# Layer 0 edge pass: degree counted from the destination one-hot through the vector accumulator and carried through the window-sum path, replacing the bf16 one-hot copy and its four matmuls

A Trainium2 kernel in raw Bass, reviewed for correctness before it was run.

## The reference

~~~python
import numpy as np
import jax
import jax.numpy as jnp
def _softmax(x, axis=-1):
    return jax.nn.softmax(x, axis=axis)
def _gelu(x):
    return jax.nn.gelu(x, approximate=True)
def _silu(x):
    return jax.nn.silu(x)
def _sigmoid(x):
    return jax.nn.sigmoid(x)
def _layernorm(x, axis=-1, eps=1e-05):
    m = jnp.mean(x, axis=axis, keepdims=True)
    v = jnp.var(x, axis=axis, keepdims=True)
    return (x - m) / jnp.sqrt(v + eps)
def _scatter_add(tgt, idx, src, axis=0):
    return tgt.at[idx].add(src)
def _segment_sum(src, seg, n):
    return jax.ops.segment_sum(src, seg, n)
kernel_name = 'mk_gnn_resnorm_d2_gnn_r8_48f0ff'
def setup_inputs(seed: int=0):
    np.random.seed(seed)
    _w = jnp.asarray
    def _rec_inputs():
        import jax
        import jax.numpy as jnp
        _gk = jax.random.key(seed)
        x = -0.000202 + 1 * jax.random.normal(jax.random.fold_in(_gk, 1), (6250, 128), jnp.float32)
        _s = jax.random.randint(jax.random.fold_in(_gk, 2), (100000,), 0, 6250, jnp.int32)
        _d = jax.random.randint(jax.random.fold_in(_gk, 3), (100000,), 0, 6250, jnp.int32)
        _loop = jnp.arange(6250, dtype=jnp.int32)
        src = jnp.concatenate([_s, _d, _loop])
        dst = jnp.concatenate([_d, _s, _loop])
        _o = jnp.argsort(dst, stable=True)
        src = src[_o]
        dst = dst[_o]
        edge_attr_64 = -7.08334e-05 + 0.999895 * jax.random.normal(jax.random.fold_in(_gk, 12), (206250, 64), jnp.float32)
        return (x, src, dst, edge_attr_64)
    x, src, dst, edge_attr_64 = _rec_inputs()
    def _L0_gnn_setup():
        import jax, jax.numpy as jnp
        import numpy as np
        N_NODES = 6250
        N_EDGES = 75000
        IN_DIM = 128
        EDGE_DIM = 64
        OUT_DIM = 128
        AVG_D_LOG = 2.5
        EPS = 1e-05
        POST_IN = (4 * 3 + 1) * IN_DIM
        key = jax.random.key(seed)
        ks = jax.random.split(key, 10)
        node_feat = jax.random.normal(ks[0], (N_NODES, IN_DIM), dtype=jnp.float32)
        edge_feat = jax.random.normal(ks[1], (N_EDGES, EDGE_DIM), dtype=jnp.float32)
        src = jax.random.randint(ks[2], (N_EDGES,), 0, N_NODES, dtype=jnp.int32)
        dst = jax.random.randint(ks[3], (N_EDGES,), 0, N_NODES, dtype=jnp.int32)
        pre_in = 2 * IN_DIM + EDGE_DIM
        W_pre = jax.random.normal(ks[4], (pre_in, IN_DIM), dtype=jnp.float32) / np.sqrt(pre_in)
        b_pre = jnp.zeros((IN_DIM,), dtype=jnp.float32)
        W_post1 = jax.random.normal(ks[5], (POST_IN, OUT_DIM), dtype=jnp.float32) / np.sqrt(POST_IN)
        b_post1 = jnp.zeros((OUT_DIM,), dtype=jnp.float32)
        W_post2 = jax.random.normal(ks[6], (OUT_DIM, OUT_DIM), dtype=jnp.float32) / np.sqrt(OUT_DIM)
        b_post2 = jnp.zeros((OUT_DIM,), dtype=jnp.float32)
        return {'node_feat': node_feat, 'edge_feat': edge_feat, 'src': src, 'dst': dst, 'W_pre': W_pre, 'b_pre': b_pre, 'W_post1': W_post1, 'b_post1': b_post1, 'W_post2': W_post2, 'b_post2': b_post2}
    _L0_gnn_all = _L0_gnn_setup()
    _L0_gnn_in = {k: v for k, v in _L0_gnn_all.items() if k in ('W_pre', 'b_pre', 'W_post1', 'b_post1', 'W_post2', 'b_post2')}
    del _L0_gnn_all
    def _L1_gnn_setup():
        import jax, jax.numpy as jnp
        import numpy as np
        N = 6250
        IN_DIM = 128
        OUT_DIM = 128
        HEADS = 2
        EPS = 1e-05
        NEG_SLOPE = 0.2
        def _add_self_loops(edge_index, num_nodes):
            loop = jnp.arange(num_nodes, dtype=edge_index.dtype)
            src = jnp.concatenate([edge_index[0], loop])
            dst = jnp.concatenate([edge_index[1], loop])
            return (src, dst)
        def _layernorm(h, gamma, beta):
            mu = jnp.mean(h, axis=-1, keepdims=True)
            var = jnp.mean(jnp.square(h - mu), axis=-1, keepdims=True)
            return (h - mu) * jax.lax.rsqrt(var + EPS) * gamma + beta
        def _silu(h):
            return h * jax.nn.sigmoid(h)
        def _gcn_conv(x, src, dst, W, b, num_nodes):
            h = x @ W
            deg = jnp.zeros((num_nodes,), h.dtype).at[dst].add(1.0)
            dinv = jnp.where(deg > 0, jax.lax.rsqrt(jnp.maximum(deg, 1.0)), 0.0)
            norm = dinv[src] * dinv[dst]
            msg = h[src] * norm[:, None]
            out = jnp.zeros((num_nodes, h.shape[1]), h.dtype).at[dst].add(msg)
            return out + b
        def _gat_conv(x, src, dst, W, att_src, att_dst, b, num_nodes, heads):
            C = W.shape[1] // heads
            h = (x @ W).reshape(num_nodes, heads, C)
            a_src = jnp.sum(h * att_src, axis=-1)
            a_dst = jnp.sum(h * att_dst, axis=-1)
            e = a_src[src] + a_dst[dst]
            e = jnp.where(e > 0, e, NEG_SLOPE * e)
            m = jax.ops.segment_max(e, dst, num_segments=num_nodes)
            ex = jnp.exp(e - m[dst])
            den = jax.ops.segment_sum(ex, dst, num_segments=num_nodes)
            alpha = ex / den[dst]
            msg = h[src] * alpha[:, :, None]
            out = jnp.zeros((num_nodes, heads, C), h.dtype).at[dst].add(msg)
            return jnp.mean(out, axis=1) + b
        key = jax.random.key(seed)
        ks = jax.random.split(key, 9)
        x = jax.random.normal(ks[0], (N, IN_DIM), dtype=jnp.float32)
        edge_index = jax.random.randint(ks[1], (2, 100000), 0, N, dtype=jnp.int64)
        s = 1.0 / np.sqrt(IN_DIM)
        gcn_w = jax.random.uniform(ks[2], (IN_DIM, OUT_DIM), jnp.float32, -s, s)
        gcn_b = jnp.zeros((OUT_DIM,), jnp.float32)
        so = 1.0 / np.sqrt(OUT_DIM)
        gat_w = jax.random.uniform(ks[3], (OUT_DIM, HEADS * OUT_DIM), jnp.float32, -so, so)
        att_src = jax.random.uniform(ks[4], (HEADS, OUT_DIM), jnp.float32, -so, so)
        att_dst = jax.random.uniform(ks[5], (HEADS, OUT_DIM), jnp.float32, -so, so)
        gat_b = jnp.zeros((OUT_DIM,), jnp.float32)
        ln_gamma = jnp.ones((OUT_DIM,), jnp.float32)
        ln_beta = jnp.zeros((OUT_DIM,), jnp.float32)
        return dict(x=x, edge_index=edge_index, gcn_w=gcn_w, gcn_b=gcn_b, gat_w=gat_w, att_src=att_src, att_dst=att_dst, gat_b=gat_b, ln_gamma=ln_gamma, ln_beta=ln_beta)
    _L1_gnn_all = _L1_gnn_setup()
    _L1_gnn_in = {k: v for k, v in _L1_gnn_all.items() if k in ('gcn_w', 'gcn_b', 'gat_w', 'att_src', 'att_dst', 'gat_b', 'ln_gamma', 'ln_beta')}
    del _L1_gnn_all
    return {'x': x, 'src': src, 'dst': dst, 'edge_attr_64': edge_attr_64, 'L0_gnn_W_pre': _L0_gnn_in['W_pre'], 'L0_gnn_b_pre': _L0_gnn_in['b_pre'], 'L0_gnn_W_post1': _L0_gnn_in['W_post1'], 'L0_gnn_b_post1': _L0_gnn_in['b_post1'], 'L0_gnn_W_post2': _L0_gnn_in['W_post2'], 'L0_gnn_b_post2': _L0_gnn_in['b_post2'], 'L1_gnn_gcn_w': _L1_gnn_in['gcn_w'], 'L1_gnn_gcn_b': _L1_gnn_in['gcn_b'], 'L1_gnn_gat_w': _L1_gnn_in['gat_w'], 'L1_gnn_att_src': _L1_gnn_in['att_src'], 'L1_gnn_att_dst': _L1_gnn_in['att_dst'], 'L1_gnn_gat_b': _L1_gnn_in['gat_b'], 'L1_gnn_ln_gamma': _L1_gnn_in['ln_gamma'], 'L1_gnn_ln_beta': _L1_gnn_in['ln_beta']}
def reference(x, src, dst, edge_attr_64, L0_gnn_W_pre, L0_gnn_b_pre, L0_gnn_W_post1, L0_gnn_b_post1, L0_gnn_W_post2, L0_gnn_b_post2, L1_gnn_gcn_w, L1_gnn_gcn_b, L1_gnn_gat_w, L1_gnn_att_src, L1_gnn_att_dst, L1_gnn_gat_b, L1_gnn_ln_gamma, L1_gnn_ln_beta):
    import jax
    import jax.numpy as jnp
    def _L0_gnn_ref(node_feat, edge_feat, src, dst, W_pre, b_pre, W_post1, b_post1, W_post2, b_post2):
        import jax, jax.numpy as jnp
        import numpy as np
        N_NODES = 6250
        N_EDGES = 75000
        IN_DIM = 128
        EDGE_DIM = 64
        OUT_DIM = 128
        AVG_D_LOG = 2.5
        EPS = 1e-05
        POST_IN = (4 * 3 + 1) * IN_DIM
        N = node_feat.shape[0]
        z2 = jnp.concatenate([node_feat[src], node_feat[dst], edge_feat], axis=-1)
        e = jax.nn.relu(z2 @ W_pre + b_pre)
        deg = jax.ops.segment_sum(jnp.ones((e.shape[0],), e.dtype), dst, num_segments=N)
        safe_deg = jnp.maximum(deg, 1.0)[:, None]
        s = jax.ops.segment_sum(e, dst, num_segments=N)
        mean = s / safe_deg
        mean_sq = jax.ops.segment_sum(e * e, dst, num_segments=N) / safe_deg
        var = jax.nn.relu(mean_sq - mean * mean)
        std = jnp.sqrt(var + EPS)
        mx = jax.ops.segment_max(e, dst, num_segments=N)
        mn = jax.ops.segment_min(e, dst, num_segments=N)
        has_edges = (deg > 0)[:, None]
        mean = jnp.where(has_edges, mean, 0.0)
        mx = jnp.where(has_edges, mx, 0.0)
        mn = jnp.where(has_edges, mn, 0.0)
        std = jnp.where(has_edges, std, 0.0)
        agg = jnp.concatenate([mean, mx, mn, std], axis=-1)
        logd = jnp.log(deg + 1.0)[:, None]
        amp = agg * (logd / AVG_D_LOG)
        att = agg * jnp.where(deg[:, None] > 0, AVG_D_LOG / jnp.maximum(logd, EPS), 0.0)
        h_agg = jnp.concatenate([agg, amp, att], axis=-1)
        h = jnp.concatenate([node_feat, h_agg], axis=-1)
        h = jax.nn.relu(h @ W_post1 + b_post1)
        h = h @ W_post2 + b_post2
        return h + node_feat
    def _L1_gnn_ref(x, edge_index, gcn_w, gcn_b, gat_w, att_src, att_dst, gat_b, ln_gamma, ln_beta):
        import jax, jax.numpy as jnp
        import numpy as np
        N = 6250
        IN_DIM = 128
        OUT_DIM = 128
        HEADS = 2
        EPS = 1e-05
        NEG_SLOPE = 0.2
        def _add_self_loops(edge_index, num_nodes):
            loop = jnp.arange(num_nodes, dtype=edge_index.dtype)
            src = jnp.concatenate([edge_index[0], loop])
            dst = jnp.concatenate([edge_index[1], loop])
            return (src, dst)
        def _layernorm(h, gamma, beta):
            mu = jnp.mean(h, axis=-1, keepdims=True)
            var = jnp.mean(jnp.square(h - mu), axis=-1, keepdims=True)
            return (h - mu) * jax.lax.rsqrt(var + EPS) * gamma + beta
        def _silu(h):
            return h * jax.nn.sigmoid(h)
        def _gcn_conv(x, src, dst, W, b, num_nodes):
            h = x @ W
            deg = jnp.zeros((num_nodes,), h.dtype).at[dst].add(1.0)
            dinv = jnp.where(deg > 0, jax.lax.rsqrt(jnp.maximum(deg, 1.0)), 0.0)
            norm = dinv[src] * dinv[dst]
            msg = h[src] * norm[:, None]
            out = jnp.zeros((num_nodes, h.shape[1]), h.dtype).at[dst].add(msg)
            return out + b
        def _gat_conv(x, src, dst, W, att_src, att_dst, b, num_nodes, heads):
            C = W.shape[1] // heads
            h = (x @ W).reshape(num_nodes, heads, C)
            a_src = jnp.sum(h * att_src, axis=-1)
            a_dst = jnp.sum(h * att_dst, axis=-1)
            e = a_src[src] + a_dst[dst]
            e = jnp.where(e > 0, e, NEG_SLOPE * e)
            m = jax.ops.segment_max(e, dst, num_segments=num_nodes)
            ex = jnp.exp(e - m[dst])
            den = jax.ops.segment_sum(ex, dst, num_segments=num_nodes)
            alpha = ex / den[dst]
            msg = h[src] * alpha[:, :, None]
            out = jnp.zeros((num_nodes, heads, C), h.dtype).at[dst].add(msg)
            return jnp.mean(out, axis=1) + b
        num_nodes = x.shape[0]
        src, dst = _add_self_loops(edge_index, num_nodes)
        h = _gcn_conv(x, src, dst, gcn_w, gcn_b, num_nodes)
        h = _silu(_layernorm(h, ln_gamma, ln_beta))
        h = _gat_conv(h, src, dst, gat_w, att_src, att_dst, gat_b, num_nodes, HEADS)
        h = _silu(_layernorm(h, ln_gamma, ln_beta))
        return h
    edge_index = jnp.stack([src, dst])
    x = _layernorm(x + _L0_gnn_ref(x, edge_attr_64, src, dst, L0_gnn_W_pre, L0_gnn_b_pre, L0_gnn_W_post1, L0_gnn_b_post1, L0_gnn_W_post2, L0_gnn_b_post2), axis=-1)
    x = _layernorm(x + _L1_gnn_ref(x, edge_index, L1_gnn_gcn_w, L1_gnn_gcn_b, L1_gnn_gat_w, L1_gnn_att_src, L1_gnn_att_dst, L1_gnn_gat_b, L1_gnn_ln_gamma, L1_gnn_ln_beta), axis=-1)
    return x
_drawn_inputs = setup_inputs
def setup_inputs(seed=0):
    import zlib
    import numpy as np
    out = dict(_drawn_inputs(seed))
    spreads = {'L0_gnn_b_pre': (0.0, 0.1),
     'L0_gnn_b_post1': (0.0, 0.1),
     'L0_gnn_b_post2': (0.0, 0.1),
     'L1_gnn_gcn_b': (0.0, 0.1),
     'L1_gnn_gat_b': (0.0, 0.1),
     'L1_gnn_ln_gamma': (1.0, 0.2),
     'L1_gnn_ln_beta': (0.0, 0.1)}
    factors = {'L1_gnn_att_src': 8.0, 'L1_gnn_att_dst': 8.0}
    for name, (base, spread) in spreads.items():
        noise = np.random.default_rng([zlib.crc32(name.encode()), seed]).standard_normal(out[name].shape)
        drawn = base * np.exp(spread * noise) if base else spread * noise
        out[name] = jnp.asarray(drawn.astype(out[name].dtype))
    for name, factor in factors.items():
        out[name] = (out[name] * factor).astype(out[name].dtype)
    return out
~~~

## The kernel before

This version passed the check below.

Parts that the change does not touch are left out, as marked.

~~~python
from contextlib import ExitStack
import concourse.bass as bass
from concourse import mybir
F32 = mybir.dt.float32
BF16 = mybir.dt.bfloat16
F16 = mybir.dt.float16
I32 = mybir.dt.int32
ALU = mybir.AluOpType
ACT = mybir.ActivationFunctionType
ds = bass.ds
N = 6250
E = 206250
NP = 6400
NB = NP // 128
CH = 512
NPR = (E + 2 * CH - 1) // (2 * CH)
NCH = 2 * NPR
EP = NCH * CH
COLS = EP // 128
W = 32
WB0 = 64
TMAX = 816
TJ = (TMAX + 127) // 128
TP = TJ * 128
TK = 2 * TMAX + 24
TLESS = 64
BIG = 1.0e30
EPS = 1e-5
WD = 6
DW = 30
DB = WD * DW
ND = 23
NW = ND * DW
JB = 6
JF = 4
JN = JF + (ND - 1) * JB
RUN = 256
NR = (NW + 127) // 128
FAR = 2.0 ** 22
KW = 64 + W
GROUPS = [(g * 512, min(512, NP - g * 512)) for g in range((NP + 511) // 512)]
class Entry:
# ... lines 43 to 48 left out
    def uses(self, m, n=0):
        return (self.i + (self.o + m * (1 + n))) // m
    def first(self, m):
        return isinstance(self.i, int) and self.i + self.o < m
def pipeline(eng, T, U, D, stages):
    for i in range(D):
        for lag, f in stages:
# ... lines 56 to 76 left out
def build(nc, d, out, upto=99):
    with ExitStack() as top:
        def sem(name):
            return top.enter_context(nc.semaphore(name))
        def sbt(stack, name, shape, dt=F32):
            return stack.enter_context(nc.sbuf_tensor(name, shape, dt))
        def pst(stack, name, shape, dt=F32):
            return stack.enter_context(nc.psum_tensor(name, shape, dt))
        def dram(name, shape, dt=F32):
            return nc.dram_tensor(name, shape, dt).ap()
        Atab = dram("Atab", [NP, 128])
        Btab = dram("Btab", [NP, 128])
        MM = dram("MM", [2, EP], BF16)
        MD = dram("MD", [NCH, 128, 12], I32)
        DF = dram("DF", [EP])
        TBI = dram("TBI", [2 * TP], I32)
        TBF = dram("TBF", [TP], F32)
        X1D = dram("X1D", [NP, 128])
        XS = dram("XS", [NP, 128])
        RPD = dram("RPD", [NP])
        VL = dram("VL", [EP + 384, 2])
        WTD = dram("WTD", [2, NR * 128])
        TAB = dram("TAB", [NP, 130])
        ADT = dram("ADT", [NP, 2])
        DQ = dram("DQ", [3, NP])
        DEG = dram("DEG", [NP])
# ... lines 103 to 115 left out
        with ExitStack() as ph:
# ... lines 117 to 180 left out
            def _(e):
                e.memset(ident[:, :], 0.0).then_inc(p_c, 1)
                e.wait_ge(p_c, 1)
                e.affine_select(out=ident[:, :], in_=ident[:, :], compare_op=ALU.not_equal, fill=1.0,
                                base=0, pattern=[[-1, 128]], channel_multiplier=1).then_inc(p_c, 1)
                e.memset(ones[:, :], 1.0).then_inc(p_c, 1)
                e.memset(onesb[:, :], 1.0).then_inc(p_c, 1)
                e.iota(iotaW[:, :], pattern=[[1, WB0]], base=0, channel_multiplier=0,
                       allow_small_or_imprecise_dtypes=True).then_inc(p_c, 1)
                e.iota(cols[:, 5:6], pattern=[[0, 1]], base=0, channel_multiplier=1,
                       allow_small_or_imprecise_dtypes=True).then_inc(p_c, 1)
                e.iota(iotaC[:, :], pattern=[[1, NPR]], base=0, channel_multiplier=0,
                       allow_small_or_imprecise_dtypes=True).then_inc(p_c, 1)
                e.iota(tcol[:, :], pattern=[[128, TJ]], base=0, channel_multiplier=1,
                       allow_small_or_imprecise_dtypes=True).then_inc(p_c, 1)
                e.iota(odd[:, :], pattern=[[0, 1]], base=0, channel_multiplier=1).then_inc(p_c, 1)
                e.memset(bpre[:, :], 0.0).then_inc(p_c, 1)
# ... lines 198 to 203 left out
                e.wait_ge(p_tab, 2)
                e.dma_start(TBI.rearrange("(k j p) -> p k j", k=2, p=128), tabi[:, :, :], allow_slow_non_contiguous=True).then_inc(p_fin, 16)
                e.dma_start(TBF.rearrange("(j p) -> p j", p=128), tabf[:, 1, :], allow_slow_non_contiguous=True).then_inc(p_fin, 16)
                e.wait_ge(p_fin, 80)
                e.dma_start(tb[0:1, 0:2 * TMAX].rearrange("a (k n) -> a k n", k=2), TBI.rearrange("(a k n) -> a k n", a=1, k=2)[:, :, 0:TMAX]).then_inc(p_fin, 16)
                e.dma_start(baseF[:, 0:TMAX], TBF[0:TMAX].partition_broadcast(128)).then_inc(p_fin, 16)
                e.wait_ge(p_fin, 112)
            @blk.tensor
            def _(e):
                e.wait_ge(p_in, 48)
                e.wait_ge(p_c, 3)
                for b in range(NB):
# ... lines 216 to 221 left out
                    e.matmul(t[:, 128:256], xb, wsd[:, 1, :], start=True, stop=False)
                    e.matmul(t[:, 128:256], ones[:, :], bpre[:, :], start=False, stop=True).then_inc(p_mm, 1)
                    if b == 0:
                        e.wait_ge(p_rw, 1)
                        for k in range(2):
                            n = (NPR, NCH)[k]
                            e.matmul(pb[k][:, 0:n], ones[0:1, :], rows[0:1, k, 0:n],
                                     start=True, stop=True).then_inc(p_bc, 1)
            @blk.scalar
            def _(e):
                for k in range(2):
                    e.dma_start(rowi[0:1, k, 0:NCH],
                                d["lin"][1:1 + EP].rearrange("(a c b) -> a c b", a=1, b=CH)[:, :, k * (CH - 1)],
                                allow_slow_non_contiguous=True).then_inc(p_row, 16)
                def chunks(g):
                    n = min(128, NCH - g * 128)
# ... lines 238 to 242 left out
                for b in range(NB):
                    g = b // 5
                    e.wait_ge(p_mm, b + 1)
                    if b % 5 == 0 and g >= 2:
                        e.wait_ge(p_out[g % 2], 32 * (g // 2))
                    e.copy(stg[:, g % 2, b % 5, :], pw[b % 4][:, 0:256]).then_inc(p_ev, 1)
                for g in range(4):
                    n = min(128, NCH - g * 128)
# ... lines 251 to 263 left out
            def _(e):
                ch = Chain(e, p_d)
                R = lambda k: rows[0:1, k, 0:NCH]
# ... lines 267 to 275 left out
                Q = lambda k: rows[0:1, k, 0:NPR]
# ... lines 277 to 387 left out
def wait(e, s, v):
    if not isinstance(v, int) or v > 0:
        e.wait_ge(s, v)
def keep(e, regs, j, b):
# ... lines 392 to 395 left out
def wait_sync(e, s, v, pad):
    e.wait_ge(s, v)
    e.sem_inc(pad, 1)
def load_T(e, tb, k):
    return e.value_load(tb[0:1, TK + k:TK + k + 1], min_val=NCH - TLESS, max_val=TMAX - TLESS) + TLESS
def chunk_of(e, tb, j):
    return e.value_load(tb[0:1, ds(j.at(), 1)], min_val=0, max_val=NCH - 1)
def pair_of(e, tb, j):
    return e.value_load(tb[0:1, ds(j.at(), 1)], min_val=0, max_val=NCH - 2)
def wait_pair(e, s, j, n):
    if j.o % 2 == 0:
        e.wait_ge(s[j.slot(4) // 2], n * j.uses(4))
def base_of(e, tb, j):
    return e.value_load(tb[0:1, ds(j.at() + TMAX, 1)], min_val=0, max_val=N)
def phase_l0(nc, d, v):
    sbt, pst = v["sbt"], v["pst"]
    used = []
    def sem(name):
        used.append(nc.alloc_semaphore(name=name))
        return used[-1]
    acc, baseF, tb = v["acc"], v["baseF"], v["tb"]
    ident, iotaW, nid, onesb = v["ident"], v["iotaW"], v["nid"], v["onesb"]
    Atab, Btab, MM, MD, DF = v["Atab"], v["Btab"], v["MM"], v["MD"], v["DF"]
    with ExitStack() as ph:
        ms = sbt(ph, "ms", [128, 4, 4], I32)
        md = sbt(ph, "md", [128, 4, 8], I32)
        ZR = sbt(ph, "ZR", [128, 4, CH])
        WB = sbt(ph, "WB", [128, 4, 128])
        dstb = tb[:, :].bitcast(F32).rearrange("p (a n) -> p a n", a=4)
        mm2 = sbt(ph, "mm2", [128, 2, 2, 2 * CH], BF16)
        G = sbt(ph, "G", [128, 4, 4, 128])
        EE = sbt(ph, "EE", [128, 4, 2, CH])
        oh = sbt(ph, "oh", [128, 4, 8, W])
        ohb = sbt(ph, "ohb", [128, 4, 4, W], BF16)
        ST = sbt(ph, "ST", [128, 2, 2, CH])
        BS = sbt(ph, "BS", [128, 2, 2, CH])
        SN = sbt(ph, "SN", [128, 2, 2, 128])
        I2 = sbt(ph, "I2", [128, 2, W])
        Z = pst(ph, "Z", [128, CH])
        ET = [pst(ph, f"ET{k}", [128, CH]) for k in range(2)]
        SS = pst(ph, "SS", [128, 512])
        SX = pst(ph, "SX", [128, 512])
        BK = [pst(ph, f"BK{k}", [128, CH]) for k in range(2)]
        TT = pst(ph, "TT", [128, 512])
        S1v = [TT[:, q * W:q * W + 6 * W].rearrange("p (a n) -> p a n", a=3)[:, :, 0:W] for q in range(2)]
        S2v = [TT[:, (3 - q) * W:(7 - q) * W].rearrange("p (a n) -> p a n", a=2)[:, :, 0:W] for q in range(2)]
        l_we = sem("l_we")
        l_ms = [sem(f"l_ms{k}") for k in range(2)]
        l_md = [sem(f"l_md{k}") for k in range(2)]
        l_in = [sem(f"l_in{k}") for k in range(2)]
        l_db = [sem(f"l_db{k}") for k in range(2)]
        l_m = [sem(f"l_m{k}") for k in range(2)]
        l_g = [v["sem"](f"l_g{k}") for k in range(4)]
        s_zr = sem("l_zr")
        s_oh = sem("l_oh")
        s_p1 = sem("l_p1")
        s_d2 = sem("l_d2")
        s_r = sem("l_r")
        s_a1 = sem("l_a1")
        s_p2 = sem("l_p2")
        s_p2t = sem("l_p2t")
        s_e1 = sem("l_e1")
        s_t1 = sem("l_t1")
        s_d3 = sem("l_d3")
        s_p3 = [sem(f"l_p3{a}") for a in range(2)]
        s_a2 = [sem(f"l_a2{a}") for a in range(2)]
        s_sq = sem("l_sq")
        s_p4 = sem("l_p4")
        s_e2 = sem("l_e2")
        s_d4a = sem("l_d4a")
        s_d4b = sem("l_d4b")
        s_i = sem("l_i")
        s_pool = v["s_pool"]
        s_pad = v["s_pad"]
        s_sync = v["s_sync"]
        blk = ph.enter_context(nc.Block())
        U, D = 4, 8
        @blk.sync
        def _(e):
            for k in range(4):
                e.dma_start(WB[0:64, k, :], d["wpre"][256:320, :]).then_inc(l_we, 16)
            T = load_T(e, tb, 0)
            regs = [e.alloc_register(f"l_chunk{k}") for k in range(4)]
            def loads(j):
# ... lines 480 to 483 left out
                bases = base_of(e, tb, j), base_of(e, tb, o)
                k, e0, done = j.slot(4), c * CH, j.at(-2)
                r = k // 2
                two = slice(k, k + 2)
                if not j.first(4):
                    wait_sync(e, l_g[k], 64 * j.uses(4, -1), s_sync)
                    wait_sync(e, l_g[k + 1], 64 * j.uses(4, -1), s_sync)
                e.dma_start(ms[:, two, :], d["meta"][ds(c, 2), :, 0:4].rearrange("a p s -> p a s")).then_inc(l_ms[r], 16)
                if not j.first(4):
                    wait_sync(e, s_p1, done, s_sync)
                e.dma_start(ZR[0:64, two, :].rearrange("p a n -> p (a n)"), d["eft"][:, ds(e0, 2 * CH)]).then_inc(l_in[r], 16)
                for h in range(2):
                    e.dma_start(WB[64:KW, k + h, :], Btab[ds(bases[h], W), :]).then_inc(l_in[r], 16)
                if not j.first(4):
                    wait_sync(e, s_zr, done, s_sync)
                e.dma_start(dstb[64:KW, two, :].rearrange("p a n -> p (a n)"),
                            DF[ds(e0, 2 * CH)].partition_broadcast(W)).then_inc(l_db[r], 16)
            def load_dst(j):
                if j.o % 2:
                    return
                k = j.slot(4)
                c = e.snap(regs[k], min_val=0, max_val=NCH - 2)
                if not j.first(4):
                    wait_sync(e, s_oh, j.at(-2), s_sync)
                e.dma_start(md[:, k:k + 2, :], MD[ds(c, 2), :, 4:12].rearrange("a p s -> p a s")).then_inc(l_md[k // 2], 16)
            pipeline(e, T, U, D, [(0, loads), (2, load_dst)])
        @blk.gpsimd
        def _(e):
            T = load_T(e, tb, 0)
            def gather(j):
                k = j.slot(4)
                wait_pair(e, l_ms, j, 16)
                if not j.first(4):
                    wait(e, s_d2, j.at(-3))
                e.sem_inc(s_pool, 1)
                for s in range(4):
                    e.indirect_dma_start(G[:, k, s, :], None, Atab,
                                         bass.IndirectOffsetOnAxis(ap=ms[:, k, s:s + 1], axis=0)).then_inc(l_g[k], 16)
            pipeline(e, T, U, D, [(0, gather)])
        @blk.vector
        def _(e):
            e.memset(ST[:, :, :, :], 0.0).then_inc(s_i, 1)
            e.memset(SN[:, :, :, :], 0.0).then_inc(s_i, 1)
            halves = ident[:, :].rearrange("p (a h n) -> p a h n", a=2, h=2)
            e.tensor_tensor(I2[:, :, :], halves[:, :, 0, :], halves[:, :, 1, :], ALU.add).then_inc(s_i, 1)
            e.wait_ge(s_i, 3)
            T = load_T(e, tb, 0)
            def d1(j):
                k = j.slot(4)
                wait_pair(e, l_db, j, 16)
                e.tensor_scalar(ZR[64:KW, k, :], dstb[64:KW, k, :], baseF[64:KW, ds(j.at(), 1)], nid[64:KW, 0:1],
                                ALU.subtract, ALU.is_equal).then_inc(s_zr, 1)
            def d2(j):
                wait(e, s_p1, j.at(1))
                wait(e, l_g[j.slot(4)], 64 * j.uses(4))
                e.tensor_tensor(EE[:, j.slot(4), 1, :], Z[:, :],
                                G[:, j.slot(4), :, :].rearrange("p s f -> p (s f)"), ALU.add).then_inc(s_d2, 1)
            def hot(j):
                k = j.slot(4)
                wait_pair(e, l_md, j, 16)
                if not j.first(4):
                    wait(e, s_p4, j.at(-3))
                e.scalar_tensor_tensor(oh[:, k, :, :], iotaW[:, 0:W].unsqueeze(1).to_broadcast([128, 8, W]),
                                       baseF[:, ds(j.at(), 1)],
                                       md[:, k, :].unsqueeze(2).to_broadcast([128, 8, W]),
                                       ALU.add, ALU.is_equal).then_inc(s_oh, 1)
            def d3(j):
                k, q = j.slot(4), j.slot(2)
                wait(e, s_p2t, j.at(1))
                wait_pair(e, l_m, j, 16)
                if not j.first(1):
                    wait(e, s_d3, j.at())
                e.tensor_tensor_scan(ST[:, q, 0, :], mm2[:, k // 2, 0, ds(k % 2 * CH, CH)], ET[q][:, :], ST[:, 1 - q, 0, CH - 1:CH],
                                     ALU.mult, ALU.max)
                e.tensor_tensor_scan(ST[:, q, 1, :], mm2[:, k // 2, 1, ds(k % 2 * CH, CH)], ET[q][:, :], ST[:, 1 - q, 1, CH - 1:CH],
                                     ALU.max, ALU.min).then_inc(s_d3, 1)
            regs = [e.alloc_register(f"l_base{k}") for k in range(4)]
            def base(j):
                keep(e, regs, j, base_of(e, tb, j))
            def d4(j, S, n, lo, turn, s_out):
                b = kept(e, regs, j)
                wait(e, s_t1, turn)
                if not j.first(1):
                    wait(e, s_out, j.at())
                a = acc[:, lo:lo + n, ds(b, W)]
                e.tensor_tensor(a, a, S, ALU.add).then_inc(s_out, 1)
            def d4a(j):
                d4(j, S1v[j.slot(2)], 3, 0, j.at(1), s_d4a)
            def d4b(j):
                d4(j, S2v[j.slot(2)], 2, 3, j.at(3), s_d4b)
            pipeline(e, T, U, D, [(6, d4a), (8, d4b), (4, base), (2, d2), (0, d1), (3, hot), (4, d3)])
        @blk.scalar
        def _(e):
            T = load_T(e, tb, 0)
            def a1(j):
                q = j.slot(4)
                wait(e, s_d2, j.at(1))
                e.activation(EE[:, q, 0, :], EE[:, q, 1, :], ACT.Relu).then_inc(s_r, 1)
                wait(e, s_r, j.at(1))
                e.activation(EE[:, q, 1, :], EE[:, q, 0, :], ACT.Square).then_inc(s_sq, 1)
            def half(j):
                k = j.slot(4)
                wait(e, s_oh, j.at(1))
                e.copy(ohb[:, k, :, :], oh[:, k, 0:4, :]).then_inc(s_a1, 1)
            def masks(j):
                if j.o % 2:
                    return
                c = pair_of(e, tb, j)
                r = j.slot(4) // 2
                if not j.first(4):
                    wait(e, s_d3, j.at(-2))
                    e.sem_inc(s_pad, 1)
                e.dma_start(mm2[:, r, :, :], MM[:, ds(c * CH, 2 * CH)].partition_broadcast(128)).then_inc(l_m[r], 16)
            def back(j, a):
                q = j.slot(2)
                wait(e, s_p3[a], j.at(1))
                e.copy(BS[:, q, a, :], BK[a][:, :]).then_inc(s_a2[a], 1)
            def a2a(j):
                back(j, 0)
            def a2b(j):
                back(j, 1)
            def e1(j):
                wait(e, s_p2, j.at(1))
                if j.first(1):
                    e.wait_ge(s_i, 3)
                if not j.first(2):
                    wait(e, s_t1, j.at(-1))
                q = j.slot(2)
                p = slice(2 * q * W, (2 * q + 2) * W)
                e.copy(SN[p, q, :, :], SS[p, 0:256].rearrange("p (a n) -> p a n", a=2)).then_inc(s_e1, 1)
            def e2(j):
                wait(e, s_p4, j.at(1))
                wait(e, s_t1, j.at(1))
                q = j.slot(2)
                p = slice(2 * (1 - q) * W, 2 * (2 - q) * W)
                e.copy(SN[p, q, :, :], SX[p, 0:256].rearrange("p (a n) -> p a n", a=2)).then_inc(s_e2, 1)
            pipeline(e, T, U, D, [(5, e1), (2, a1), (2, masks), (3, half), (5, a2a), (5, a2b), (6, e2)])
        @blk.tensor
        def _(e):
            e.wait_ge(l_we, 64)
            e.wait_ge(s_i, 3)
            T = load_T(e, tb, 0)
            def p1(j):
                q, k = j.slot(2), j.slot(4)
                wait(e, s_zr, j.at(1))
                wait_pair(e, l_in, j, 48)
                if not j.first(1):
                    wait(e, s_d2, j.at())
                for s in range(4):
                    mm = e.matmul(Z[:, s * 128:(s + 1) * 128], ZR[0:KW, k, s * 128:(s + 1) * 128], WB[0:KW, k, :],
                                  start=True, stop=True)
                mm.then_inc(s_p1, 1)
            def p2(j):
                q, k = j.slot(2), j.slot(4)
                wait(e, s_sq, j.at(1))
                for s in range(4):
                    mm = e.transpose(ET[q][:, s * 128:(s + 1) * 128], EE[:, k, 0, s * 128:(s + 1) * 128], ident[:, :])
                mm.then_inc(s_p2t, 1)
                wait(e, s_oh, j.at(1))
                for s in range(4):
                    r = 2 * q + s % 2
                    mm = e.matmul(SS[r * W:(r + 1) * W, 0:256], oh[:, k, s, :], EE[:, k, :, s * 128:(s + 1) * 128],
                                  start=(s < 2), stop=(s >= 2))
                mm.then_inc(s_p2, 1)
            def halves(j):
                for a in range(2):
                    t = e.matmul(TT[:, (1 + a) * 2 * W:(2 + a) * 2 * W], SN[:, j.slot(2), a, :],
                                 I2[:, :, :].rearrange("p a n -> p (a n)"), start=True, stop=True)
                return t
            def turn(j):
                wait(e, s_e1, j.at(1))
                wait(e, s_e2, j.at(-1))
                if not j.first(1):
                    wait(e, s_d4a, j.at())
                wait(e, s_d4b, j.at(-2))
                return halves(j)
            def t1(j):
                turn(j)
                wait(e, s_a1, j.at(1))
                for s in range(4):
                    mm = e.matmul(TT[:, W * j.slot(2):W * j.slot(2) + W], onesb[:, :], ohb[:, j.slot(4), s, :], start=(s == 0), stop=(s == 3))
                mm.then_inc(s_t1, 1)
            def t2(j):
                if j.o >= -2:
                    wait(e, s_e2, j.at(1))
                    wait(e, s_d4a, T)
                    wait(e, s_d4b, j.at())
                    halves(j).then_inc(s_t1, 1)
            def p3(j, a):
                q = j.slot(2)
                if a == 0:
                    wait(e, s_d3, j.at(1))
                for s in range(4):
                    mm = e.transpose(BK[a][:, s * 128:(s + 1) * 128], ST[:, q, a, s * 128:(s + 1) * 128], ident[:, :])
                mm.then_inc(s_p3[a], 1)
            def p3a(j):
                p3(j, 0)
            def p3b(j):
                p3(j, 1)
            def p4(j):
                q, k = j.slot(2), j.slot(4)
                wait(e, s_a2[1], j.at(1))
                for s in range(4):
                    r = 2 * (1 - q) + s % 2
                    mm = e.matmul(SX[r * W:(r + 1) * W, 0:256], oh[:, k, 4 + s, :], BS[:, q, :, s * 128:(s + 1) * 128],
                                  start=(s < 2), stop=(s >= 2))
                mm.then_inc(s_p4, 1)
            pipeline(e, T, U, D, [(6, p4), (5, p3a), (5, p3b), (1, p1), (5, t1), (7, t2), (3, p2)])
    recycle(nc, used)
def steps(n, stages, before=None):
    for i in range(n + max(lag for lag, _ in stages)):
        if before is not None and i < n:
            before(i)
        for lag, f in stages:
            if 0 <= i - lag < n:
                f(i - lag)
def recycle(nc, used):
# ... lines 701 to 705 left out
    for s in used:
        nc.release_semaphore(s)
def phase_n1(nc, d, v):
    sbt, pst = v["sbt"], v["pst"]
    used = []
    def sem(name):
        used.append(nc.alloc_semaphore(name=name))
# ... lines 713 to 716 left out
    NG = len(GROUPS)
    with ExitStack() as ph:
# ... lines 719 to 740 left out
        PP = [pst(ph, f"PP{k}", [128, 512]) for k in range(3)]
        PY = pst(ph, "PY", [128, 512])
        TR = [pst(ph, f"TR{k}", [128, 512]) for k in range(2)]
        XT = pst(ph, "XT", [128, 512])
        DG = pst(ph, "DG", [128, 512])
# ... lines 746 to 920 left out
        def _(e):
# ... lines 922 to 945 left out
            def k(g):
                c, n, _ = cols(g)
                e.wait_ge(s_s, g + 1)
                e.copy(acc[:, 1, c], XT[:, 0:n]).then_inc(s_k, 1)
            steps(NG, [(2, h), (4, rs), (6, k), (0, roots)])
        @blk.tensor
        def _(e):
            e.wait_ge(s_dv, 1)
            e.transpose(DG[:, 0:NB], nm[:, 3, :], ident[0:NB, 0:NB]).then_inc(s_tq, 1)
            e.wait_ge(s_su, 1)
            e.matmul(DG[0:NB, 128:129], tri[:, :], c2[:, 0:1], start=True, stop=True).then_inc(s_ba, 1)
            e.wait_ge(n_w, 64)
            def y(g):
                _, n, _ = cols(g)
                e.wait_ge(s_h, g + 1)
                if g >= 1:
                    e.wait_ge(s_e, g)
                e.matmul(PY[:, 0:n], w2[:, :], hh[:, g % 2, 0:n], start=True, stop=True).then_inc(s_y, 1)
            def r(g):
                c, n, nb = cols(g)
# ... lines 966 to 1002 left out
def phase_sum(nc, d, v):
    sbt, pst = v["sbt"], v["pst"]
    used = []
    def sem(name):
        used.append(nc.alloc_semaphore(name=name))
# ... lines 1008 to 1011 left out
    with ExitStack() as ph:
# ... lines 1013 to 1015 left out
        VA = sbt(ph, "VA", [128, 2, 2, NR * 128])
# ... lines 1017 to 1027 left out
        G = sbt(ph, "Gc", [128, 4, 4, 128])
        oh = sbt(ph, "ohc", [128, 4, 4, W])
        CP = [pst(ph, f"CP{k}", [128, 512]) for k in range(2)]
        OT = [pst(ph, f"OT{k}", [128, 512]) for k in range(2)]
        S = [pst(ph, f"Sc{k}", [128, 512]) for k in range(2)]
        TV = [pst(ph, f"TV{k}", [128, 512]) for k in range(2)]
        rest = acc[:, 2:5, :].rearrange("p a n -> p (a n)")
        C = [rest[:, k * NB * DB:(k + 1) * NB * DB].rearrange("p (h n) -> p h n", h=NB) for k in range(2)]
        before = rest[:, NB * DB:NB * DB + 4 * NR * RUN]
        R = before[:, 0:2 * NR * RUN].rearrange("p (g n) -> p g n", g=NR)
# ... lines 1038 to 1080 left out
        def _(e):
            e.dma_start(rr[:, :], RPD[0:(NW + 1) * WD].rearrange("(a w k) -> a w k", a=1, k=WD)[:, :, 0],
                        allow_slow_non_contiguous=True).then_inc(l_rr, 16)
            e.dma_start(v["gw"][:, :], d["gcnw"]).then_inc(v["l_gw"], 16)
            e.dma_start(v["gwT"][:, :, :], d["gatwT"].rearrange("(h c) f -> c h f", h=2)).then_inc(v["l_gw"], 16)
# ... lines 1086 to 1091 left out
            def load(x):
                k = x.slot(4)
                c = e.value_load(tb[0:1, ds(nth(e, j0, x), 1)], min_val=0, max_val=NCH - 1)
                if not x.first(4):
                    wait_sync(e, l_g[k], 64 * x.uses(4, -1), s_sync)
                    wait_sync(e, s_oh, x.at(-3), s_sync)
                e.dma_start(meta[:, k, :], d["meta"][ds(c, 1), :, :].rearrange("a p s -> (a p) s")).then_inc(l_mt[k], 16)
            for o in range(4):
                load(Entry(0, o))
            e.wait_ge(s_lim, 1)
            e.dma_start(WTD.rearrange("(a k) n -> a k n", a=1), wt[:, :, :]).then_inc(l_wt, 16)
            e.wait_ge(l_wt, 16)
            e.dma_start(wc[:, :, :], WTD.rearrange("k (g p) -> p k g", p=128), allow_slow_non_contiguous=True).then_inc(l_wt, 16)
            with e.bass.Fori(4, entries(e), 4, engines=bass.OrderedEngineSet([e.engine])) as i:
                for o in range(4):
                    load(Entry(i, o))
        @blk.gpsimd
        def _(e):
            e.iota(iotaD[:, :], pattern=[[1, WD * NB]], base=0, channel_multiplier=0,
                   allow_small_or_imprecise_dtypes=True).then_inc(s_io, 1)
            e.iota(iotaR[:, :], pattern=[[1, RUN]], base=0, channel_multiplier=0,
                   allow_small_or_imprecise_dtypes=True).then_inc(s_io, 1)
            e.iota(wb[:, :], pattern=[[128, NR]], base=0, channel_multiplier=1,
                   allow_small_or_imprecise_dtypes=True).then_inc(s_io, 1)
            def gather(x):
                k = x.slot(4)
# ... lines 1118 to 1125 left out
            X = entries(e)
# ... lines 1127 to 1138 left out
        def _(e):
# ... lines 1140 to 1196 left out
            def onehot(x):
# ... lines 1198 to 1201 left out
                e.scalar_tensor_tensor(oh[:, k, :, :], iotaW[:, 0:W].unsqueeze(1).to_broadcast([128, 4, W]),
                                       baseF[:, ds(nth(e, j0, x), 1)],
                                       meta[:, k, 4:8].unsqueeze(2).to_broadcast([128, 4, W]),
                                       ALU.add, ALU.is_equal).then_inc(s_oh, 1)
            def add(x):
                b = e.value_load(tb[0:1, ds(nth(e, j0, x) + TMAX, 1)], min_val=0, max_val=N)
# ... lines 1208 to 1260 left out
        def _(e):
            e.sem_inc(s_ap, 2)
            e.wait_ge(s_jt, 1)
            X = entries(e)
# ... lines 1265 to 1270 left out
            def gathered(x):
                k, q = x.slot(4), x.slot(2)
                wait(e, s_oh, x.at(1))
                wait(e, l_g[k], 64 * x.uses(4))
                if not x.first(2):
# ... lines 1276 to 1317 left out
def phase_gcn(nc, d, v):
    sem, sbt, pst = v["sem"], v["sbt"], v["pst"]
    acc, ident, ones, dinv = v["acc"], v["ident"], v["ones"], v["dinv"]
    TAB, ADT = v["TAB"], v["ADT"]
    NG = len(GROUPS)
    with ExitStack() as ph:
# ... lines 1324 to 1333 left out
        Q = [pst(ph, f"Q{k}", [128, 512]) for k in range(2)]
        HT = pst(ph, "HT", [128, 512])
        AB = pst(ph, "AB", [128, 512])
        LR = [pst(ph, f"LR{k}", [128, 512]) for k in range(2)]
        PV = AB[:, 500:504]
# ... lines 1339 to 1403 left out
        def _(e):
# ... lines 1405 to 1439 left out
            def gg(g):
# ... lines 1441 to 1443 left out
                AV = AB[:, 0:4 * nb].rearrange("p (b k) -> p b k", k=4)
# ... lines 1445 to 1452 left out
                ch.raises(s_g)
            def first(g):
                f1(g)
                if g == 0:
# ... lines 1457 to 1498 left out
def phase_gat(nc, d, v):
# ... lines 1500 to 1502 left out
    with ExitStack() as ph:
        meta = sbt(ph, "metat", [128, 8, 12], I32)
        G = sbt(ph, "Gt", [128, 8, 4, 130])
# ... lines 1506 to 1508 left out
        M = sbt(ph, "M", [128, 2, 4, W, 2])
        i2 = sbt(ph, "i2", [128, 2 * W])
        lr = sbt(ph, "lrt", [1, 2, 2 * W])
        TE = sbt(ph, "TE", [128, 2, 256])
        EX = sbt(ph, "EX", [128, 2, 256])
        P = sbt(ph, "P", [128, 2, 256])
# ... lines 1515 to 1521 left out
        MT = [pst(ph, f"MT{k}", [128, CH]) for k in range(2)]
        LT = pst(ph, "LT", [128, 512])
        NL = pst(ph, "NL", [128, 512])
        PT = [pst(ph, f"PT{k}", [128, CH]) for k in range(2)]
        SR = [pst(ph, f"SR{k}", [128, 512]) for k in range(2)]
# ... lines 1527 to 1555 left out
        U, D = 8, 8
        @blk.sync
        def _(e):
            T = load_T(e, tb, 1)
            def load(j):
# ... lines 1561 to 1565 left out
                if not j.first(8):
                    wait_sync(e, s_a1, j.at(-6), s_sync)
                    wait_sync(e, s_lt0, j.at(-6), s_sync)
                e.dma_start(meta[:, k:k + 2, :], d["meta"][ds(c, 2), :, :].rearrange("a p s -> p a s")).then_inc(l_mt[k // 2], 16)
                for h in range(2):
                    e.dma_start(ad[:, k + h, :], ADT[ds(bases[h], W), :].rearrange("(a n) h -> a (n h)", a=1).to_broadcast([2, 2 * W])).then_inc(l_mt[k // 2], 16)
            pipeline(e, T, U, D, [(0, load)])
        @blk.gpsimd
        def _(e):
            T = load_T(e, tb, 1)
# ... lines 1576 to 1587 left out
        def _(e):
            e.memset(neg[:, :], -1.0).then_inc(s_i, 1)
            e.tensor_tensor(i2[:, :], ident[:, 0:2 * W], ident[:, 2 * W:4 * W], ALU.add).then_inc(s_i, 1)
            T = load_T(e, tb, 1)
            base = {}
            regs = [e.alloc_register(f"g_base{k}") for k in range(8)]
            L = lambda b: acc[0:1, 3:5, ds(b, W)]
            UD = lambda b: ((slice(0, 128), acc[:, 1:3, ds(b, W)], 0), (slice(32, 33), acc[32:33, 3:5, ds(b, W)], 4 * W))
            sr = lambda j, p, o: SR[j.slot(2)][p, o:o + 2 * W].rearrange("p (n h) -> p h n", h=2)
            def window(j):
                q = j.slot(2)
                e.tensor_scalar(iob[:, q, :], iotaW[:, 0:W], baseF[:, ds(j.at(), 1)], None, ALU.add).then_inc(s_iob, 1)
            def outside(j):
                k, q = j.slot(8), j.slot(2)
# ... lines 1602 to 1616 left out
            def highest(j):
                q = j.slot(2)
                wait(e, s_t1, j.at(1))
                e.tensor_reduce(lt[:, q, 0:1], MT[q][:, 0:256], mybir.AxisListType.X, ALU.max).then_inc(s_mx, 1)
            def score(j):
# ... lines 1622 to 1628 left out
            def new_max(j):
# ... lines 1630 to 1637 left out
                e.tensor_tensor(ln[:, q, :, :], lr[:, q, :].unsqueeze(1).to_broadcast([1, 2, 2 * W]),
                                LT[0:1, 2 * W:4 * W].unsqueeze(1).to_broadcast([1, 2, 2 * W]), ALU.max).then_inc(s_ln, 1)
            def step_max(j):
                q = j.slot(2)
                wait(e, s_ln, j.at(1))
                e.tensor_tensor(df[:, q, :].rearrange("p (n h) -> p h n", h=2), L(base[0]),
                                ln[:, q, 0, :].rearrange("p (n h) -> p h n", h=2), ALU.subtract).then_inc(s_df, 1)
            def leak(j):
                q = j.slot(2)
                wait(e, s_a1, j.at(1))
                e.scalar_tensor_tensor(TE[:, q, :], TE[:, q, :], 0.2, TE[:, q, :], ALU.mult, ALU.max).then_inc(s_lk, 1)
            def rescale(j):
# ... lines 1650 to 1664 left out
        def _(e):
            T = load_T(e, tb, 1)
            def a1(j):
                k, q = j.slot(8), j.slot(2)
                wait(e, s_mx, j.at(1))
                if not j.first(2):
                    wait(e, s_ex, j.at(-1))
                e.activation(TE[:, q, :], MT[q][:, 0:256], ACT.Identity, bias=ad[:, k, 0:1]).then_inc(s_a1, 1)
            def a2(j):
                wait(e, s_df, j.at(1))
                e.activation(sc[:, j.slot(4), :], df[:, j.slot(2), :], ACT.Exp).then_inc(s_sc, 1)
            def keep_max(j):
                b = base_of(e, tb, j)
                e.copy(acc[0:1, 3:5, ds(b, W)], ln[:, j.slot(2), 0, :].rearrange("p (n h) -> p h n", h=2)).then_inc(s_st, 1)
            def a3(j):
                q = j.slot(2)
                wait(e, s_t3, j.at(1))
                e.copy(nl[:, q, :], NL[:, 0:1]).then_inc(s_nl, 1)
                wait(e, s_lk, j.at(1))
                wait(e, s_nl, j.at(1))
                e.activation(EX[:, q, :], TE[:, q, :], ACT.Exp, bias=nl[:, q, 0:1],
                             accum_out=dsum[:, j.slot(4), :]).then_inc(s_ex, 1)
            def a4(j):
                q = j.slot(2)
                wait(e, s_t4, j.at(1))
                e.copy(P[:, q, :], PT[q][:, 0:256]).then_inc(s_p, 1)
            pipeline(e, T, U, D, [(5, a4), (4, a3), (2, a1), (3, a2), (3, keep_max)])
        @blk.tensor
        def _(e):
            e.wait_ge(s_i, 2)
            T = load_T(e, tb, 1)
            def t1(j):
                q = j.slot(2)
                wait(e, s_m, j.at(1))
                if not j.first(2):
                    wait(e, s_a1, j.at(-1))
                for s in range(2):
                    m = e.transpose(MT[q][:, s * 128:(s + 1) * 128],
                                    M[:, q, 2 * s:2 * s + 2, :, :].rearrange("p s n h -> p (s n h)"), ident[:, :])
                m.then_inc(s_t1, 1)
            def t2(j):
                wait(e, s_lt, j.at(1))
                e.transpose(LT[0:1, 0:4 * W], lt[:, j.slot(2), 2:3], ident[:, :]).then_inc(s_t2, 1)
            def t3(j):
                wait(e, s_ln, j.at(1))
                e.matmul(NL[:, 0:1], ln[:, j.slot(2), :, :].rearrange("p s n -> p (s n)"), neg[:, :],
                         start=True, stop=True).then_inc(s_t3, 1)
            def t4(j):
                q = j.slot(2)
# ... lines 1714 to 1730 left out
def phase_n3(nc, d, v, out):
    sem, sbt, pst = v["sem"], v["sbt"], v["pst"]
    acc, ident, X1D = v["acc"], v["ident"], v["X1D"]
    NG, NB, R = len(GROUPS), NP // 128, 3
    with ExitStack() as ph:
# ... lines 1736 to 1749 left out
        H = [[pst(ph, f"H{h}{k}", [128, 512]) for k in range(2)] for h in range(2)]
        DN = pst(ph, "DN", [128, 512])
# ... lines 1752 to 1802 left out
        def _(e):
            e.wait_ge(s_den, 32)
            e.transpose(DN[:, 0:2 * NB], dt[:, :], ident[0:2 * NB, 0:2 * NB]).then_inc(s_td, 1)
            e.wait_ge(w, 64)
            def mm(g):
# ... lines 1808 to 1954 left out
def make(nc, arrays, upto=99):
    d = {k: nc.dram_tensor("in_" + k, x.shape, mybir.dt.from_np(x.dtype), kind="ExternalInput").ap()
         for k, x in arrays.items()}
    out = nc.dram_tensor("out_0_dram", (N, 128), F32, kind="ExternalOutput").ap()
# ... lines 1959 to 1969 left out
~~~

## The change

The degree of each node in a window used to come from a bf16 copy of the one-hot and four ones-matmuls per entry. Now the instruction that builds the destination one-hot in `ZR` also sums each row into `DC`. A small matmul places that count in column 256 of `SS`, `e1` evacuates it with the sums, and one matmul with a broadcast stationary operand spreads it over all partitions. This removes a ScalarE copy and, net, two matmuls per entry, along with `ohb` and the semaphore `l_a1`.

~~~diff
--- before.py
+++ after.py
@@ -413,9 +413,9 @@
     def sem(name):
         used.append(nc.alloc_semaphore(name=name))
         return used[-1]
     acc, baseF, tb = v["acc"], v["baseF"], v["tb"]
-    ident, iotaW, nid, onesb = v["ident"], v["iotaW"], v["nid"], v["onesb"]
+    ident, iotaW, nid = v["ident"], v["iotaW"], v["nid"]
     Atab, Btab, MM, MD, DF = v["Atab"], v["Btab"], v["MM"], v["MD"], v["DF"]
     with ExitStack() as ph:
         ms = sbt(ph, "ms", [128, 4, 4], I32)
         md = sbt(ph, "md", [128, 4, 8], I32)
@@ -425,12 +425,13 @@
         mm2 = sbt(ph, "mm2", [128, 2, 2, 2 * CH], BF16)
         G = sbt(ph, "G", [128, 4, 4, 128])
         EE = sbt(ph, "EE", [128, 4, 2, CH])
         oh = sbt(ph, "oh", [128, 4, 8, W])
-        ohb = sbt(ph, "ohb", [128, 4, 4, W], BF16)
+        DC = sbt(ph, "DC", [128, 4, 1])
+        IZ = sbt(ph, "IZ", [128, 2, W])
         ST = sbt(ph, "ST", [128, 2, 2, CH])
         BS = sbt(ph, "BS", [128, 2, 2, CH])
-        SN = sbt(ph, "SN", [128, 2, 2, 128])
+        SN = sbt(ph, "SN", [128, 2, 257])
         I2 = sbt(ph, "I2", [128, 2, W])
         Z = pst(ph, "Z", [128, CH])
         ET = [pst(ph, f"ET{k}", [128, CH]) for k in range(2)]
         SS = pst(ph, "SS", [128, 512])
@@ -450,9 +451,8 @@
         s_oh = sem("l_oh")
         s_p1 = sem("l_p1")
         s_d2 = sem("l_d2")
         s_r = sem("l_r")
-        s_a1 = sem("l_a1")
         s_p2 = sem("l_p2")
         s_p2t = sem("l_p2t")
         s_e1 = sem("l_e1")
         s_t1 = sem("l_t1")
@@ -522,18 +522,23 @@
             pipeline(e, T, U, D, [(0, gather)])
         @blk.vector
         def _(e):
             e.memset(ST[:, :, :, :], 0.0).then_inc(s_i, 1)
-            e.memset(SN[:, :, :, :], 0.0).then_inc(s_i, 1)
+            e.memset(SN[:, :, :], 0.0).then_inc(s_i, 1)
+            e.memset(IZ[:, 1, :], 0.0).then_inc(s_i, 1)
+            e.tensor_copy(IZ[:, 0, :], ident[:, 2 * W:3 * W]).then_inc(s_i, 1)
             halves = ident[:, :].rearrange("p (a h n) -> p a h n", a=2, h=2)
             e.tensor_tensor(I2[:, :, :], halves[:, :, 0, :], halves[:, :, 1, :], ALU.add).then_inc(s_i, 1)
-            e.wait_ge(s_i, 3)
+            e.wait_ge(s_i, 5)
             T = load_T(e, tb, 0)
             def d1(j):
                 k = j.slot(4)
                 wait_pair(e, l_db, j, 16)
-                e.tensor_scalar(ZR[64:KW, k, :], dstb[64:KW, k, :], baseF[64:KW, ds(j.at(), 1)], nid[64:KW, 0:1],
-                                ALU.subtract, ALU.is_equal).then_inc(s_zr, 1)
+                if not j.first(4):
+                    wait(e, s_p2t, j.at(-3))
+                e.scalar_tensor_tensor(ZR[64:KW, k, :], dstb[64:KW, k, :], baseF[64:KW, ds(j.at(), 1)],
+                                       nid[64:KW, 0:1].to_broadcast([W, CH]), ALU.subtract, ALU.is_equal,
+                                       accum_out=DC[64:KW, k, :]).then_inc(s_zr, 1)
             def d2(j):
                 wait(e, s_p1, j.at(1))
                 wait(e, l_g[j.slot(4)], 64 * j.uses(4))
                 e.tensor_tensor(EE[:, j.slot(4), 1, :], Z[:, :],
@@ -580,12 +585,8 @@
                 wait(e, s_d2, j.at(1))
                 e.activation(EE[:, q, 0, :], EE[:, q, 1, :], ACT.Relu).then_inc(s_r, 1)
                 wait(e, s_r, j.at(1))
                 e.activation(EE[:, q, 1, :], EE[:, q, 0, :], ACT.Square).then_inc(s_sq, 1)
-            def half(j):
-                k = j.slot(4)
-                wait(e, s_oh, j.at(1))
-                e.copy(ohb[:, k, :, :], oh[:, k, 0:4, :]).then_inc(s_a1, 1)
             def masks(j):
                 if j.o % 2:
                     return
                 c = pair_of(e, tb, j)
@@ -604,25 +605,25 @@
                 back(j, 1)
             def e1(j):
                 wait(e, s_p2, j.at(1))
                 if j.first(1):
-                    e.wait_ge(s_i, 3)
+                    e.wait_ge(s_i, 5)
                 if not j.first(2):
                     wait(e, s_t1, j.at(-1))
                 q = j.slot(2)
                 p = slice(2 * q * W, (2 * q + 2) * W)
-                e.copy(SN[p, q, :, :], SS[p, 0:256].rearrange("p (a n) -> p a n", a=2)).then_inc(s_e1, 1)
+                e.copy(SN[p, q, :], SS[p, 0:257]).then_inc(s_e1, 1)
             def e2(j):
                 wait(e, s_p4, j.at(1))
                 wait(e, s_t1, j.at(1))
                 q = j.slot(2)
                 p = slice(2 * (1 - q) * W, 2 * (2 - q) * W)
-                e.copy(SN[p, q, :, :], SX[p, 0:256].rearrange("p (a n) -> p a n", a=2)).then_inc(s_e2, 1)
-            pipeline(e, T, U, D, [(5, e1), (2, a1), (2, masks), (3, half), (5, a2a), (5, a2b), (6, e2)])
+                e.copy(SN[p, q, 0:256], SX[p, 0:256]).then_inc(s_e2, 1)
+            pipeline(e, T, U, D, [(5, e1), (2, a1), (2, masks), (5, a2a), (5, a2b), (6, e2)])
         @blk.tensor
         def _(e):
             e.wait_ge(l_we, 64)
-            e.wait_ge(s_i, 3)
+            e.wait_ge(s_i, 5)
             T = load_T(e, tb, 0)
             def p1(j):
                 q, k = j.slot(2), j.slot(4)
                 wait(e, s_zr, j.at(1))
@@ -637,18 +638,19 @@
                 q, k = j.slot(2), j.slot(4)
                 wait(e, s_sq, j.at(1))
                 for s in range(4):
                     mm = e.transpose(ET[q][:, s * 128:(s + 1) * 128], EE[:, k, 0, s * 128:(s + 1) * 128], ident[:, :])
-                mm.then_inc(s_p2t, 1)
+                e.matmul(SS[2 * q * W:2 * (q + 1) * W, 256:257], IZ[64:KW, :, :].rearrange("p a n -> p (a n)"), DC[64:KW, k, :],
+                         start=True, stop=True).then_inc(s_p2t, 1)
                 wait(e, s_oh, j.at(1))
                 for s in range(4):
                     r = 2 * q + s % 2
                     mm = e.matmul(SS[r * W:(r + 1) * W, 0:256], oh[:, k, s, :], EE[:, k, :, s * 128:(s + 1) * 128],
                                   start=(s < 2), stop=(s >= 2))
                 mm.then_inc(s_p2, 1)
             def halves(j):
                 for a in range(2):
-                    t = e.matmul(TT[:, (1 + a) * 2 * W:(2 + a) * 2 * W], SN[:, j.slot(2), a, :],
+                    t = e.matmul(TT[:, (1 + a) * 2 * W:(2 + a) * 2 * W], SN[:, j.slot(2), a * 128:(a + 1) * 128],
                                  I2[:, :, :].rearrange("p a n -> p (a n)"), start=True, stop=True)
                 return t
             def turn(j):
                 wait(e, s_e1, j.at(1))
@@ -658,12 +660,10 @@
                 wait(e, s_d4b, j.at(-2))
                 return halves(j)
             def t1(j):
                 turn(j)
-                wait(e, s_a1, j.at(1))
-                for s in range(4):
-                    mm = e.matmul(TT[:, W * j.slot(2):W * j.slot(2) + W], onesb[:, :], ohb[:, j.slot(4), s, :], start=(s == 0), stop=(s == 3))
-                mm.then_inc(s_t1, 1)
+                e.matmul(TT[:, 0:2 * W], SN[:, j.slot(2), 256:257].to_broadcast([128, 128]), I2[:, :, :].rearrange("p a n -> p (a n)"),
+                         start=True, stop=True).then_inc(s_t1, 1)
             def t2(j):
                 if j.o >= -2:
                     wait(e, s_e2, j.at(1))
                     wait(e, s_d4a, T)
~~~

## The check

The check is the build for the chip, then a run in the instruction-level simulator with its race detector on. The run must end, and the outputs must be finite and agree with the reference within bounds. The ways it can end:

A. it passes
B. a data race: two accesses to the same memory (SBUF, PSUM or DRAM) that nothing orders, a PSUM bank conflict among them
C. a semaphore race: a wait that different increments can meet, or an increment or clear that is not ordered with a wait and can change what the wait sees
D. deadlock or hang: instructions wait on each other for ever, whether the build finds the cycle, the simulator stops, or the run times out
E. NaN or inf turns up in an output or on the way
F. wrong values: finite, but they differ from the reference by more than the check allows
G. a read of memory that was never written or still holds another tile's data, or an access out of bounds
H. the build refuses the kernel: no space, an operand or instruction that the hardware rules do not allow, or a check of the builder such as low-precision accumulation
I. the chip stops the program with an error

## The review, before the run

**DC.** `d1(j)` writes slot j%4 and the new matmul in `p2(j)` reads it. For the read after write, `p1(j)` on the same in-order PE stream has already waited `s_zr` to j+1, two steps earlier. For slot reuse, `wait(e, s_p2t, j.at(-3))` means matmuls 0..j-4 have finished, and `s_p2t` now sits on the matmul that reads DC. `d3` still finds ET complete, because the four transposes precede that matmul and PE completes in order.

**Deadlock through the new wait.** At step i, DVE's `d1(i)` needs `p2(i-4)`, which PE runs in its step i-1.
- In that PE step, `p1(i-2)` needs `d1(i-2)` and `d2(i-3)`.
- `t1(i-6)` needs `e1(i-6)`, `e2(i-7)`, `d4a(i-7)` and `d4b(i-9)`.
- `p3a(i-6)` needs `d3(i-6)`.
- `p2(i-4)` itself needs `a1(i-4)`, which needs `d2(i-4)`.

Every DVE item lies in step i-1 or earlier. `d2(i-2)` and `d4a(i-6)`, which stand before `d1(i)`, already require PE step i-1. The first guarded trip, j=4, waits for 1, which `p2(0)` gives. `d1` does not run in the drain. No cycle.

**SS.** The count goes to 64 partitions of half q, column 256. The last reader of that half is `e1(j-2)`. PE runs `t1(j-2)` before `p2(j)` in one step, and `turn` waits `s_e1` to j-1. `e1(j-1)` may run meanwhile, but on the other two quadrants, as before. The later `start=(s < 2)` matmuls clear written-bits over the bank and quadrant but not the data, as the Trainium skill's PSUM page says. Nothing accumulates into column 256 afterwards. The old TT code already relied on this.

**SN.** `e1` writes 257 columns of half q. `e2` writes only 0:256 of the other half, so column 256 there keeps the memset zero. Reuse waits `s_t1`, now on the matmul that reads column 256. A row of 257 fp32 keeps 4-byte alignment.

**Layout.** `IZ[64:96]` is identity beside zeros, so SS rows 64q..64q+31 hold the count and the next 32 hold zero. `I2` adds rows n and n+32 of each half. For q=0, TT[:, 0:64] is [deg, 0]; for q=1 it is [0, deg]. `S1v[q]` reads TT[:, 32q:32q+32], so it gets deg in both cases, on all partitions because the stationary column is broadcast. The extra 32 columns are free to overwrite because `turn` waits for `d4a(j-1)`.

**Setup count.** There are five increments of `s_i`, and the waits on DVE, ScalarE and PE are all raised to 5.

**Removed `s_a1`.** Its only waiter is gone. `oh` reuse is still covered by `s_p4`, since `p4` follows `p2` on PE.

**Values.** `(dstb - baseF) == nid` and `iotaW + baseF == md` select the same edges if DF and MD carry the same destinations. The builder of those tables is not shown. Bases up to N suggest that padding goes to row 6250, outside the output. Counts are at most 512 and exact in fp32.

**Space.** Dropping `ohb` frees 1024 bytes per partition. DC, IZ and the wider SN add about 280.

**Least trusted place.** It is `scalar_tensor_tensor(..., accum_out=DC[64:KW, k, :])`. The design needs that accumulator to add the comparison results, not fold them with `is_equal`. Moving from `tensor_scalar` to the three-operand form looks chosen for that. All its inputs start at partition 64.

Next comes the K=32, M=64 matmul at row 64. Its start partitions are legal multiples of 32, and the following K=128 matmul into the same quadrants shares its rows. The zero-step stationary operand is third: an fp32 read with step 0, for which no rule shown is broken.

A 82%, B 3%, C 1%, D 2%, E 1%, F 5%, G 1%, H 5%, I 0%.

Forecast: A.

## The result

The version passed the check. It also gave the right result on a Trainium2 chip.

## Which parts matter

Each of these was run through the same check:

- the change without its part at lines 454 to 529 (from `s_a1 = sem("l_a1")`) of the kernel before: was refused by the build ("IndexError: too many indices for AP: access pattern is 3-dimensional, but 4 were indexed /   line 1958, in make: build(nc, d, out, upto) /   line 371, in build: phase_l0(nc, d, locals())")

## Why

The version passed the check and gave the right result on a Trainium2 chip. What follows is read from the code. It takes `j.at(n)` as the entry number plus n, which the counts agree with, though the body of `Entry` is left out.

**DC slot reuse.** `DC` has four slots. `d1(j)` writes slot j%4, which `p2(j-4)` read. `wait(e, s_p2t, j.at(-3))` waits for j-3 increments, so `p2` of entries 0 to j-4 has finished its count matmul. The wait is needed. At step i the vector engine has already run `d4a(i-6)`, which requires `t1(i-6)`, in tensor step i-1. In that step `p2` stands after `t1`, so the earlier waits cover `p2(i-5)` but not `p2(i-4)`. Dropping the wait, or leaving the `s_p2t` increment on the last transpose, would leave the reuse unordered (not run).

**No cycle from that wait.** In tensor step i-1, the work up to `p2(i-4)` asks the vector engine for `d1(i-2)`, `d2(i-3)`, `d3(i-6)`, `d4a(i-7)` and `d4b(i-9)`. All belong to vector step i-1 or earlier, ahead of `d1(i)`. The ScalarE work it needs, up to `e1(i-6)`, rests on earlier tensor and vector steps. The first guarded entry, j=4, waits for 1.

**SS column 256.** The count matmul in `p2(j)` now stands before `wait(e, s_oh, j.at(1))`. The last reader of its half is `e1(j-2)`. `t1(j-2)` runs earlier in the same tensor step, and `turn` waits `s_e1` to j-1, which covers it. `e1(j-1)` may still be reading, but on the other two quadrants. The later `start=(s < 2)` matmuls clear written-bits and not data, as the Trainium skill's page on PSUM states, so column 256 keeps its count.

**SN column 256.** `IZ` has 32 zero columns beside the identity, so the count matmul writes all 64 rows that `e1` copies. With M=32, half of those rows would be copied from PSUM that no line shown writes. `e2` copies only `0:256`. Copying 257 columns there would bring in `SX` column 256, which no line shown writes (neither run). Column 256 in the other half of each `SN` slot therefore keeps its memset zero.

**TT layout.** Slot q holds its count in half q. `I2` sums rows n and n+32 of each half, so `TT[:, 0:2 * W]` is the count in block q and zero in the other block. `S1v[q]` starts at column q*W and reads the count. The zero block overwrites what `d4a(j-1)` read, and `turn` waits for `d4a(j-1)` first.

**Setup.** Five instructions now raise `s_i`, and the three waits ask for 5. A wait left at 3 would no longer prove that `IZ[:, 0, :]` and `I2` are written.

**The accumulator.** Degrees divide the sums in `reference`, so the passing result supports that `accum_out` adds the comparison results and starts afresh at each instruction. Counts of at most 512 are exact in fp32. Both tensor inputs and the pointer scalar start at partition 64.

The one run with a part left out was refused by the build with "too many indices for AP: access pattern is 3-dimensional, but 4 were indexed". That fits the old `SN[:, :, :, :]` memset meeting the new three-dimensional `SN`. It shows that these parts belong together and settles nothing about any wait.

## On a chip

A simulator pass alone leaves open when the vector accumulator's write lands relative to the `s_zr` increment. The Trainium skill's page on VectorE perf modes treats such an op as two instructions, the main one and an accumulator read. It also leaves open the zero-step fp32 stationary operand of the matmul in `t1`; the right result on a Trainium2 chip answers both for the run made.

## The review in hindsight

The forecast of A was right. The steps that decided it were the count for `wait(e, s_p2t, j.at(-3))` against four `DC` slots, the step-by-step cycle check, and the `I2` layout worked out for both values of q. It also named the accumulator of `scalar_tensor_tensor` as the least trusted place, which nothing shown before the run settles.

There is one real slip. In the deadlock part it says that `t1(i-6)` needs `e2(i-7)`. The line is `wait(e, s_e2, j.at(-1))`, which asks for i-7 increments and so covers `e2` only up to entry i-8. That entry is the one that last filled the other half of the same `SN` slot. The true requirement is weaker than the one written, so the conclusion stands.

The review closed the `DC` reuse by the new wait but did not ask whether the older waits already implied it. They reach `p2(i-5)` only, so the wait is load-bearing.

## What to carry to other kernels

When a result is moved into a spare column of an existing buffer, check every other writer and copier of that buffer: which rows and columns each covers, and that every copied cell has been written. When a semaphore gains a second use, check that its increment sits on the last instruction whose reads it must prove finished, or on a later compute instruction of the same engine, and redo the ring count for the new buffer. A later matmul with the start flag in the same PSUM bank and quadrant does not erase data beside its output, so a finished column survives if nothing writes to it again; its reader must still be ordered against those matmuls.
